# A change to a kernel

A Trainium2 kernel in raw Bass. Each change is traced through the code before it is run; then its result is given, and at the end why.

## The inputs

From the reference program:

~~~python
kernel_name = 'mk_lm_tower_d1_tok_ids512_r4_a87ce0'
~~~

The reference program's inputs, by name, type and shape:

~~~text
x: int32 [16, 128]
L0_tok_emb_2: float32 [25000, 128]
L0_tok_emb_3: float32 [25000, 128]
L0_tok_emb_4: float32 [25000, 128]
L0_tok_proj_w: float32 [128, 384]
L0_tok_proj_b: float32 [128]
L0_attn_Wq: float32 [128, 128]
L0_attn_bq: float32 [128]
L0_attn_Wk: float32 [128, 128]
L0_attn_bk: float32 [128]
L0_attn_Wv: float32 [128, 128]
L0_attn_bv: float32 [128]
L0_attn_Wo: float32 [128, 128]
L0_attn_bo: float32 [128]
L0_ffn_gate_weight: float32 [1, 128, 8]
L0_ffn_experts: float32 [8, 128, 128]
~~~

## The kernel

This version passes the check below. Parts that the changes do not touch are left out, as marked.

~~~python
from contextlib import ExitStack
import concourse.bass as bass
from concourse import mybir
F32 = mybir.dt.float32
BF16 = mybir.dt.bfloat16
F16 = mybir.dt.float16
I32 = mybir.dt.int32
U32 = mybir.dt.uint32
ALU = mybir.AluOpType
ACT = mybir.ActivationFunctionType
AX = mybir.AxisListType
P = 128
T, S, D = 16, 128, 128
H = 8
HD = D // H
NG = 3
VOCAB = 25000
E = 8
CAP = S // E
SUPER = 4
TPS = 4
SPT = P // T
SPS = SPT * TPS
SINKHORN_ITERS = 8
LN_EPS = 1e-5
GATE_EPS = 1e-6
ROUND = float(3 * 2 ** 22)
NO_ROW = float(2 ** 20)
UP = 64.0
WINDOW = 4
W_PROJ = 0
W_V = W_PROJ + NG * D
W_O = W_V + D
W_Q = W_O + D
W_K = W_Q + D
W_GATE = W_K + D
W_BIAS = W_GATE + E
W_ALL = W_BIAS + 4
C_IDENT = 0
C_GROUP = C_IDENT + P
C_COS = C_GROUP + 8
C_SIN = C_COS + T
C_ALL_OF_ROW = C_SIN + T
C_ROW_OF = C_ALL_OF_ROW + P
C_LATER = C_ROW_OF + T
C_SLOT = C_LATER + P
C_ALL = C_SLOT + CAP
class Chain:
    def __init__(self, eng, sem, per=0):
        self.eng, self.sem, self.per, self.n = eng, sem, per, 0
    def begin(self):
        self.n = 0
    def step(self, ins, k=0):
        self.n += 1
        ins.then_inc(self.sem, 1)
        self.eng.wait_ge(self.sem, k * self.per + self.n)
def wait_freed(eng, sem, count):
    if not (isinstance(count, int) and count == 0):
        eng.wait_ge(sem, count)
def lm_layer(nc, x_win, emb_2, emb_3, emb_4, weights, experts, bias_rows, consts, rope, pick, edge, out):
    with ExitStack() as ctx:
        def sb(name, shape, dt=F32):
            return ctx.enter_context(nc.sbuf_tensor(name, shape, dt))
        def sem(name):
            return ctx.enter_context(nc.semaphore(name))
        def halves(name, shape):
            return [sb(name + "_hi", shape, F16), sb(name + "_lo", shape, F16)]
# ... lines 68 to 89 left out
        xn = sb("xn", [P, TPS, D])
# ... lines 91 to 95 left out
        QT = sb("QT", [P, 2, SPS, T], F16)
        KT = halves("KT", [P, SPS, T])
        V1 = halves("V1", [P, TPS, H, HD + 1])
        Qx = sb("Qx", [P, 2, SPS, H, T], F16)
        smax = sb("smax", [P, SPS])
        prob = sb("prob", [P, SPS, T])
        PT = sb("PT", [P, 2, TPS * H, T], F16)
# ... lines 103 to 106 left out
        h2 = sb("h2", [P, TPS, D])
        x2 = sb("x2", [P, TPS, D])
# ... lines 109 to 115 left out
        KA = sb("KA", [P, P])
        KAT = sb("KAT", [P, P])
        R = sb("R", [P, T])
# ... lines 119 to 124 left out
        G = sb("G", [P, P])
# ... lines 126 to 142 left out
        bank = [ctx.enter_context(nc.psum_tensor(f"bank{n}", [P, 512], F32)) for n in range(8)]
        PV, HX, QB, KB, VB, SB, PB = (0, 1), 2, 3, 4, 5, 6, 7
        EMBT = (*PV, QB, KB)
        h2_dram = nc.dram_tensor("h2_scratch", (S * T, D), F32, kind="Internal").ap()
        x2_dram = nc.dram_tensor("x2_scratch", (S * T, D), F32, kind="Internal").ap()
# ... lines 148 to 163 left out
        max_done, rden_done = sem("max_done"), sem("rden_done")
        h_ready, hb_done = sem("h_ready"), sem("hb_done")
        xn_ready, xn_ready_a, xnT_done, xnT_hi, xnT_lo = (
            sem(n) for n in ("xn_ready", "xn_ready_a", "xnT_done", "xnT_hi", "xnT_lo"))
        q_done, k_done, v_done = sem("q_done"), sem("k_done"), sem("v_done")
        q_hi, k_hi, v_hi, q_lo, k_lo, v_lo = (sem(n) for n in ("q_hi", "k_hi", "v_hi", "q_lo", "k_lo", "v_lo"))
        qx_v, qx_a = sem("qx_v"), sem("qx_a")
        scores_done, shifted, probs_ready = sem("scores_done"), sem("shifted"), sem("probs_ready")
        PT_done, PT_hi, PT_lo, px_v, px_a = (sem(n) for n in ("PT_done", "PT_hi", "PT_lo", "px_v", "px_a"))
        pv_done, attn_ready, attnT_done, attnT_hi, attnT_lo = (
            sem(n) for n in ("pv_done", "attn_ready", "attnT_done", "attnT_hi", "attnT_lo"))
        wo_done, h2_ready, x2_ready, x2_ready_a, x2T_done, x2T_hi, x2T_lo = (
            sem(n) for n in ("wo_done", "h2_ready", "x2_ready", "x2_ready_a", "x2T_done", "x2T_hi", "x2T_lo"))
        h2_stored, x2_stored, h2s_in, x2s_in = (sem(n) for n in ("h2_stored", "x2_stored", "h2s_in", "x2s_in"))
        x2s_hi, x2s_lo, exp_scaled, exp_hi, exp_lo = (
# ... lines 179 to 190 left out
            sem(n) for n in ("yT_done", "yT_copied", "y_done", "y_hi", "y_lo", "scat_done", "gated"))
        res_ready = [sem(f"res{c}_ready") for c in range(T // 4)]
        gate_ready, split_done, out_stored = sem("gate_ready"), sem("split_done"), sem("out_stored")
        MASKS_V = 6
        MASKS_QV = 6
        LN_TILES_V = 2
        LN_H, LN_H2, LN_BOTH = slice(0, TPS), slice(TPS, 2 * TPS), slice(0, 2 * TPS)
        CHUNK = 4
        NCH = T // CHUNK
        Y_BANK = (4, 2)
        SCAT_BANK = (5, 0, 1, 5)
        ON_ACT = 1
        class Part:
            def __init__(self, k, n, tiles=(0, TPS), scores_bank=SB, probs_bank=PB):
                self.k, self.n, self.tiles = k, n, range(*tiles)
                self.scores_bank, self.probs_bank = bank[scores_bank], bank[probs_bank]
                self.at = slice(tiles[0] * SPT, tiles[1] * SPT)
                self.cols = slice(tiles[0] * P, tiles[1] * P)
        HALVES = [Part(SUPER - 1, SUPER - 1, (0, 2)), Part(SUPER - 1, SUPER, (2, 4), HX, QB)]
        def parts(k):
            return HALVES if isinstance(k, int) and k == SUPER - 1 else [Part(k, k)]
        def x2T_bank(k):
            return bank[PB if not isinstance(k, int) or k < SUPER - 2 else (VB, KB)[k - SUPER + 2]]
        block = ctx.enter_context(nc.Block())
        @block.sync
        def _(sp):
            sp.dma_start(xi[:, :, :], x_win).then_inc(x_in, 16)
            sp.dma_start(edge_sb[:, :, :], edge).then_inc(x_in, 16)
            sp.dma_start(w_sb[:, :], weights).then_inc(w_in, 16)
            sp.dma_start(rope_h[:, :, :, :], rope).then_inc(rope_in, 16)
            sp.dma_start(c_sb[:, :], consts).then_inc(c_in, 16)
# ... lines 222 to 225 left out
            def store(k, h2_count):
                rows = slice(k * TPS * P, (k + 1) * TPS * P) if isinstance(k, int) else bass.ds(k * (TPS * P), TPS * P)
                sp.wait_ge(h2_ready, h2_count)
                sp.dma_start(h2_dram[rows, :].rearrange("(i p) d -> p i d", p=P), h2[:, :, :]).then_inc(h2_stored, 16)
                sp.wait_ge(x2_ready, k + 1)
                sp.wait_ge(x2_ready_a, k + 1)
                sp.dma_start(x2_dram[rows, :].rearrange("(i p) d -> p i d", p=P), x2[:, :, :]).then_inc(x2_stored, 16)
            with sp.Fori(0, SUPER - 1) as k:
                store(k, k + 1)
            store(SUPER - 1, HALVES[-1].n + 1)
            sp.wait_ge(x2_stored, 16 * SUPER)
            sp.dma_start(x2s[:, :, :], x2_dram.rearrange("(s t) d -> s t d", t=T)).then_inc(x2s_in, 16)
# ... lines 238 to 245 left out
        def _(pool):
            tables = (emb_2, emb_3, emb_4)
            def gather(k):
# ... lines 249 to 251 left out
                for i, n in order:
# ... lines 253 to 260 left out
                    pool.indirect_dma_start(
                        emb[:, i, n, :], None, tables[n],
                        bass.IndirectOffsetOnAxis(ap=idx_all[:, tile, n:n + 1], axis=0),
                        bounds_check=VOCAB - 1, oob_is_err=False).then_inc(gathered[i], 16)
            def add_bo(k):
                pool.wait_ge(h_ready, k + 1)
                pool.tensor_tensor(hb[:, k * TPS:(k + 1) * TPS, :], h[:, :, :],
                                   brow[:, 2:3, :].to_broadcast([P, TPS, D]), ALU.add).then_inc(hb_done, 1)
            pool.memset(emb[:, 0, :, :], 0.0).then_inc(emb_cleared, 1)
            pool.wait_ge(emb_cleared, 1)
# ... lines 271 to 281 left out
            pool.wait_ge(exp_hi, 1)
            pool.tensor_tensor(exp_h[1][:, :, :], exp_sb[:, :, :], exp_h[0][:, :, :], ALU.subtract).then_inc(exp_lo, 1)
            pool.wait_ge(c_in, 16)
            pool.tensor_copy(later_bf[:, :], c_sb[:, C_LATER:C_LATER + P])
            pool.tensor_copy(ident_h[:, :], ident).then_inc(split_done, 1)
            pool.wait_ge(x2s_hi, 1)
            pool.tensor_tensor(x2s_h[1][:, :, :], x2s[:, :, :], x2s_h[0][:, :, :], ALU.subtract).then_inc(x2s_lo, 1)
            pool.wait_ge(h2s_in, 16)
            pool.wait_ge(gated, 1)
# ... lines 291 to 293 left out
        def _(act):
            def guess_rstd(n, cols):
                act.wait_ge(var_ready, n + 1)
                act.activation(log_var[:, cols], var_eps[:, cols], ACT.Ln).then_inc(ln_log, 1)
                act.wait_ge(ln_log, n + 1)
                act.activation(rstd0[:, cols], log_var[:, cols], ACT.Exp, scale=-0.5).then_inc(rstd0_ready, 1)
            def apply(n, cols, src, dst, ready):
                act.wait_ge(shift_ready, n + 1)
                for i in range(LN_TILES_V, TPS):
                    at = cols.start + i
                    ins = act.activation(dst[:, i, :], src[:, i, :], ACT.Identity, bias=shift_by[:, at:at + 1],
                                         scale=rstd[:, at:at + 1])
                ins.then_inc(ready, 1)
            def apply_h2(n, k):
                wait_freed(act, x2_stored, k * 16)
                apply(n, LN_H2, h2, x2, x2_ready_a)
            def embed(k, i):
                act.wait_ge(embT_done, k * TPS + i + 1)
                if not (isinstance(k, int) and k == 0):
                    act.wait_ge(proj_done, (k - 1) * TPS + i + 1)
                act.activation(embT[0][:, i, :], bank[EMBT[i]][:, 0:NG * D], ACT.Copy).then_inc(embT_hi, 1)
            def copy_h(k):
                act.wait_ge(proj_done, TPS * (k + 1))
                wait_freed(act, hb_done, k)
                act.activation(h[:, :, :], bank[HX][:, :].rearrange("p (i d) -> p i d", d=D), ACT.Copy,
                               scale=1 / UP).then_inc(h_ready, 1)
            def copy_xnT(k):
                act.wait_ge(xnT_done, k + 1)
                wait_freed(act, v_done, k)
                act.activation(xnT[0][:, :, :], bank[HX][:, :].rearrange("p (s t) -> p s t", t=T),
                               ACT.Copy).then_inc(xnT_hi, 1)
            def take_q(k):
                act.wait_ge(q_done, k + 1)
                wait_freed(act, qx_v, k)
                act.activation(QT[:, 0, :, :].rearrange("p s t -> p t s"), bank[QB][:, :].rearrange("p (t s) -> p t s", t=T),
                               ACT.Copy).then_inc(q_hi, 1)
            def take_k(k):
                act.wait_ge(k_done, k + 1)
                wait_freed(act, scores_done, k)
                act.activation(KT[0][:, :, :].rearrange("p s t -> p t s"), bank[KB][:, :].rearrange("p (t s) -> p t s", t=T),
                               ACT.Copy).then_inc(k_hi, 1)
            def mask_q(k, g):
                act.wait_ge(q_lo, k + 1)
                act.activation(Qx[:, :, :, g, :], QT[:, :, :, :], ACT.Copy, scale=group[:, g:g + 1]).then_inc(qx_a, 1)
            def take_v(k):
                act.wait_ge(v_done, k + 1)
                wait_freed(act, pv_done, k)
                act.activation(V1[0][:, :, :, 0:HD], bank[VB][:, :].rearrange("p (i g d) -> p i g d", i=TPS, d=HD),
                               ACT.Copy).then_inc(v_hi, 1)
            def exps(k):
                for p in parts(k):
                    act.wait_ge(shifted, p.n + 1)
                    act.activation(prob[:, p.at, :], prob[:, p.at, :], ACT.Exp, scale=1 / UP ** 2).then_inc(probs_ready, 1)
            def take_p(p):
                act.wait_ge(PT_done, p.n + 1)
                wait_freed(act, px_v, p.k)
                act.activation(PT[:, 0, p.at, :], p.probs_bank[:, p.cols].rearrange("p (a t) -> p a t", t=T),
                               ACT.Copy).then_inc(PT_hi, 1)
            def mask_p(p, g):
                act.wait_ge(PT_lo, p.n + 1)
                act.activation(Px[:, :, p.at, g, :], PT[:, :, p.at, :], ACT.Copy, scale=group[:, g:g + 1]).then_inc(px_a, 1)
            def copy_attnT(p):
                act.wait_ge(attnT_done, p.n + 1)
                act.activation(attnT[0][:, p.tiles[0]:p.tiles[-1] + 1, :],
                               p.scores_bank[:, p.cols].rearrange("p (i d) -> p i d", d=D), ACT.Copy).then_inc(attnT_hi, 1)
            def copy_x2T(k):
                act.wait_ge(x2T_done, k + 1)
                dst = x2T[0][:, :, k * SPS:(k + 1) * SPS] if isinstance(k, int) else x2T[0][:, :, bass.ds(k * SPS, SPS)]
                act.activation(dst.rearrange("p t s -> p s t"), x2T_bank(k)[:, :].rearrange("p (s t) -> p s t", t=T),
                               ACT.Copy).then_inc(x2T_hi, 1)
# ... lines 364 to 368 left out
            def take_rope(n, j):
                act.wait_ge(rope_mm, 4 * n + j + 1)
                act.activation((wq_rot, wk_rot)[n][0][:, :, 32 * j:32 * j + 32],
                               bank[4 + j][:, :].rearrange("p (t c) -> p t c", c=32), ACT.Copy,
                               scale=HD ** -0.5 if n == 0 else 1.0).then_inc(rope_hi, 1)
            for j in range(4):
                take_rope(0, j)
# ... lines 376 to 414 left out
            copy_h(2)
            guess_rstd(2, LN_BOTH)
            apply(2, LN_H, h, xn, xn_ready_a)
            exps(1)
            copy_xnT(2)
            def supertile(k, emb_next):
                p = Part(k, k)
                take_p(p)
                apply_h2(k + 1, k - 1)
                mask_p(p, 6)
                take_q(k + 1)
                mask_p(p, 7)
                take_k(k + 1)
                mask_q(k + 1, 6)
                mask_q(k + 1, 7)
                take_v(k + 1)
                copy_x2T(k - 1)
                copy_attnT(p)
                if emb_next:
                    embed(k + 2, 0)
                    embed(k + 2, 1)
                    embed(k + 2, 2)
                    embed(k + 2, 3)
                    copy_h(k + 2)
                guess_rstd(k + 2, LN_BOTH if emb_next else LN_H2)
                if emb_next:
                    apply(k + 2, LN_H, h, xn, xn_ready_a)
                exps(k + 1)
                if emb_next:
                    copy_xnT(k + 2)
            with act.Fori(1, SUPER - 2) as k:
                supertile(k, True)
            supertile(SUPER - 2, False)
            first, second = HALVES
            take_p(first)
            mask_p(first, 6)
            mask_p(first, 7)
            take_p(second)
            mask_p(second, 6)
            mask_p(second, 7)
            apply_h2(SUPER, SUPER - 2)
            copy_x2T(SUPER - 2)
            copy_attnT(first)
            copy_attnT(second)
            act.wait_ge(exp_scaled, 1)
            act.activation(exp_h[0][:, :, :], exp_sb[:, :, :], ACT.Copy).then_inc(exp_hi, 1)
            guess_rstd(SUPER + 1, LN_H2)
            apply_h2(SUPER + 1, SUPER - 1)
            copy_x2T(SUPER - 1)
            act.wait_ge(kaT_done, 1)
            act.activation(KAT[:, :], bank[1][:, 0:P], ACT.Copy).then_inc(kaT_copied, 1)
            act.wait_ge(x2s_in, 16)
            act.activation(x2s_h[0][:, :, :], x2s[:, :, :], ACT.Copy).then_inc(x2s_hi, 1)
            for step in range(NCH + 2):
                if step < NCH:
                    c = step
                    act.wait_ge(xg_done, c + 1)
                    if c >= 2:
# ... lines 473 to 499 left out
        def _(pe):
            def product(dst, w, x, start=True, stop=True):
                pe.matmul(dst, w[0], x[0], start=start, stop=False)
                pe.matmul(dst, w[0], x[1], start=False, stop=False)
                return pe.matmul(dst, w[1], x[0], start=False, stop=stop)
            def bias(dst, n):
                for part in range(2):
                    pe.matmul(dst, mean_of[:, :], brow_h[part][:, n:n + 1, :].to_broadcast([P, TPS, D]),
                              start=(part == 0), stop=False)
            def rope(n, j):
                if n == 1:
                    pe.wait_ge(rope_lo, j + 1)
                rows, w0 = slice(32 * j, 32 * j + 32), (W_Q, W_K)[n]
                product(bank[4 + j][:, :], [w_h[part][rows, w0:w0 + D] for part in range(2)],
                        [rope_h[rows, part, :, :] for part in range(2)]).then_inc(rope_mm, 1)
            def turn(k, i):
                pe.wait_ge(gathered[i], (k + 1) * (16 * NG))
                if i < 2:
                    if not isinstance(k, int) or k > 1:
                        pe.wait_ge(attn_ready, k - 1)
                else:
                    wait_freed(pe, (q_lo, k_lo)[i - 2], k)
                for n in range(NG):
                    ins = pe.transpose(bank[EMBT[i]][:, n * D:(n + 1) * D], emb[:, i, n, :], ident)
                ins.then_inc(embT_done, 1)
            def project(k, i):
                if i == 0:
                    wait_freed(pe, xnT_lo, k)
                    bias(bank[HX][:, :], 0)
                pe.wait_ge(embT_hi, k * TPS + i + 1)
                pe.wait_ge(embT_lo, k * TPS + i + 1)
                for n in range(NG):
                    ins = product(bank[HX][:, i * D:(i + 1) * D],
                                  [embT[part][:, i, n * D:(n + 1) * D] for part in range(2)],
                                  [w_h[part][:, W_PROJ + n * D:W_PROJ + (n + 1) * D] for part in range(2)],
                                  start=False, stop=(i == TPS - 1 and n == NG - 1))
                ins.then_inc(proj_done, 1)
            def transpose_xn(k):
                pe.wait_ge(xn_ready, k + 1)
                pe.wait_ge(xn_ready_a, k + 1)
                for i in range(TPS):
                    ins = pe.transpose(bank[HX][:, i * D:(i + 1) * D], xn[:, i, :], ident)
                ins.then_inc(xnT_done, 1)
            def rotated(n, b, w, done):
                for part in range(2):
                    pe.matmul(bank[b][:, :], b_rotT[part][:, :], pick_sb[:, n, :], start=(part == 0), stop=False)
                for t in range(T):
                    ins = product(bank[b][:, t * SPS:(t + 1) * SPS], [w[part][:, t, :] for part in range(2)],
                                  [xnT[part][:, :, t] for part in range(2)], start=False, stop=(t == T - 1))
                ins.then_inc(done, 1)
            def query(k):
                pe.wait_ge(xnT_hi, k + 1)
                pe.wait_ge(xnT_lo, k + 1)
                rotated(0, QB, wq_rot, q_done)
            def key():
                rotated(1, KB, wk_rot, k_done)
            def value(k):
                wait_freed(pe, v_lo, k)
                bias(bank[VB][:, :], 1)
                for i in range(TPS):
                    ins = product(bank[VB][:, i * D:(i + 1) * D],
                                  [xnT[part][:, i * SPT:(i + 1) * SPT, :].rearrange("p s t -> p (s t)") for part in range(2)],
                                  [w_h[part][:, W_V:W_V + D] for part in range(2)], start=False, stop=(i == TPS - 1))
                ins.then_inc(v_done, 1)
            def scores(k):
                for p in parts(k):
                    scores_part(p)
            def scores_part(p):
                k = p.k
                pe.wait_ge(k_lo, k + 1)
                pe.wait_ge(qx_v, k + 1)
                pe.wait_ge(qx_a, (k + 1) * (H - MASKS_QV))
                wait_freed(pe, attnT_lo, k)
                for s in range(p.at.start, p.at.stop):
                    ins = product(p.scores_bank[:, s * T:(s + 1) * T],
                                  [Qx[:, part, s, :, :].rearrange("p g t -> p (g t)") for part in range(2)],
                                  [KT[part][:, s, :] for part in range(2)])
                ins.then_inc(scores_done, 1)
            def transpose_x2(k):
                pe.wait_ge(x2_ready, k + 1)
                pe.wait_ge(x2_ready_a, k + 1)
                if isinstance(k, int) and k == SUPER - 1:
                    pe.wait_ge(k_lo, SUPER)
                elif isinstance(k, int) and k == SUPER - 2:
                    pe.wait_ge(v_lo, SUPER)
                else:
                    pe.wait_ge(PT_lo, k + 2)
                for i in range(TPS):
                    ins = pe.transpose(x2T_bank(k)[:, i * D:(i + 1) * D], x2[:, i, :], ident)
                ins.then_inc(x2T_done, 1)
            def transpose_prob(p):
                pe.wait_ge(probs_ready, p.n + 1)
                wait_freed(pe, h2_ready, p.k)
                for i in p.tiles:
                    ins = pe.transpose(p.probs_bank[:, i * P:(i + 1) * P],
                                       prob[:, i * SPT:(i + 1) * SPT, :].rearrange("p s t -> p (s t)"), ident)
                ins.then_inc(PT_done, 1)
            def weigh_v(p):
                pe.wait_ge(px_v, p.n + 1)
                pe.wait_ge(px_a, (p.n + 1) * (SPT - MASKS_V))
                pe.wait_ge(v_lo, p.k + 1)
                for i in p.tiles:
                    for g in range(H):
                        at = ((i % 2) * H + g) * (HD + 1)
                        ins = product(bank[PV[i // 2]][:, at:at + HD + 1],
                                      [Px[:, part, i * H + g, :, :].rearrange("p s t -> p (s t)") for part in range(2)],
                                      [V1[part][:, i, g, :] for part in range(2)])
                ins.then_inc(pv_done, 1)
            def transpose_attn(p):
                pe.wait_ge(attn_ready, p.n + 1)
                for i in p.tiles:
                    ins = pe.transpose(p.scores_bank[:, i * D:(i + 1) * D], attn[:, i, :], ident)
                ins.then_inc(attnT_done, 1)
            def project_out(p):
                pe.wait_ge(attnT_hi, p.n + 1)
                pe.wait_ge(attnT_lo, p.n + 1)
                wait_freed(pe, x2T_lo, p.k)
                for i in p.tiles:
                    ins = product(p.probs_bank[:, i * D:(i + 1) * D], [attnT[part][:, i, :] for part in range(2)],
                                  [w_h[part][:, W_O:W_O + D] for part in range(2)])
                ins.then_inc(wo_done, 1)
            pe.wait_ge(w_lo, 1)
            pe.wait_ge(rope_in, 16)
            for j in range(4):
                rope(0, j)
            pe.wait_ge(c_in, 16)
            pe.wait_ge(setup_done, 1)
            pe.wait_ge(rope_lo, 2)
            pe.transpose(bank[VB][0:2 * T, 0:D], b_rot[:, :, :].rearrange("p n t -> p (n t)"), ident).then_inc(brotT_done, 1)
            pe.wait_ge(w_lo, 2)
            for i in range(TPS):
                turn(0, i)
# ... lines 632 to 649 left out
            project(1, 1)
            transpose_prob(Part(0, 0))
            project(1, 2)
            project(1, 3)
# ... lines 654 to 669 left out
            transpose_xn(2)
            def supertile(k, emb_next):
                p = Part(k, k)
                transpose_prob(p)
                query(k + 1)
                key()
                weigh_v(p)
                transpose_x2(k - 1)
                value(k + 1)
                transpose_attn(p)
                if emb_next:
                    turn(k + 2, 0)
                    turn(k + 2, 1)
                    turn(k + 2, 2)
                    turn(k + 2, 3)
                project_out(p)
                if emb_next:
                    project(k + 2, 0)
                    project(k + 2, 1)
                    project(k + 2, 2)
                    project(k + 2, 3)
                scores(k + 1)
                if emb_next:
                    transpose_xn(k + 2)
            with pe.Fori(1, SUPER - 2) as k:
                supertile(k, True)
            supertile(SUPER - 2, False)
            first, second = HALVES
            transpose_prob(first)
            transpose_prob(second)
            transpose_x2(SUPER - 2)
            weigh_v(first)
            weigh_v(second)
            transpose_attn(first)
            project_out(first)
            transpose_attn(second)
            project_out(second)
            transpose_x2(SUPER - 1)
            pe.wait_ge(x2T_hi, SUPER)
            pe.wait_ge(x2T_lo, SUPER)
            for b in range(T):
                ins = product(bank[0][:, b * E:(b + 1) * E], [x2T[part][:, b, :] for part in range(2)],
                              [w_h[part][:, W_GATE:W_GATE + E] for part in range(2)])
            ins.then_inc(logits_done, 1)
            pe.wait_ge(ka_ready, 1)
            pe.wait_ge(r_ready, 1)
            pe.matmul(bank[2][:, 0:T], KA[:, :], R[:, :], start=True, stop=True).then_inc(colsum_done, 1)
            pe.transpose(bank[1][:, 0:P], KA[:, :], ident).then_inc(kaT_done, 1)
            pe.wait_ge(kaT_copied, 1)
            with pe.Fori(0, SINKHORN_ITERS - 1) as n:
                pe.wait_ge(c_ready, n + 1)
                pe.matmul(bank[3][:, 0:T], KAT[:, :], Cj[:, :], start=True, stop=True).then_inc(rowsum_done, 1)
                pe.wait_ge(r_ready, n + 2)
                pe.matmul(bank[2][:, 0:T], KA[:, :], R[:, :], start=True, stop=True).then_inc(colsum_done, 1)
            pe.wait_ge(scaled_ready, 1)
            pe.matmul(bank[3][:, 0:P], scaled[:, :], KAT[:, :], start=True, stop=True).then_inc(rowsumB_done, 1)
            pe.wait_ge(split_done, 1)
            pe.wait_ge(m_ready, 1)
            pe.matmul(bank[4][:, 0:P], later_bf[:, :], M_bf[:, :], start=True, stop=True).then_inc(later_done, 1)
            pe.wait_ge(slot_ready, 1)
            pe.transpose(bank[5][:, 0:P], slot[:, :], ident).then_inc(slotT_done, 1)
# ... lines 731 to 756 left out
            def apply_experts(c):
                pe.wait_ge(xg_hi, c + 1)
                pe.wait_ge(xg_lo, c + 1)
                if c >= 1:
                    pe.wait_ge(yT_copied, c)
                w = CHUNK * CAP
                for e in range(E):
                    ins = product(bank[3][:, e * w:(e + 1) * w], [exp_h[part][:, e, :] for part in range(2)],
                                  [xg[part][:, c % 2, e, :, :] for part in range(2)])
                ins.then_inc(yT_done, 1)
            def turn_y(c):
                pe.wait_ge(yT_copied, c + 1)
                if c >= 2:
                    pe.wait_ge(y_lo, c - 1)
                for b in range(CHUNK):
                    ins = pe.transpose(bank[Y_BANK[c % 2]][:, b * P:(b + 1) * P],
                                       yT[:, c % 2, b, :, :].rearrange("p e j -> p (e j)"), ident)
                ins.then_inc(y_done, 1)
            def scatter(c):
                pe.wait_ge(y_hi, c + 1)
                pe.wait_ge(y_lo, c + 1)
                pe.wait_ge(ohT_copied, c + 1)
                if c == NCH - 1:
                    pe.wait_ge(res_ready[0], 1)
                for b in range(CHUNK):
                    for part in range(2):
                        ins = pe.matmul(bank[SCAT_BANK[c]][:, b * D:(b + 1) * D], onehotT[:, c * CHUNK + b, :],
                                        y[part][:, c % 2, b, :], start=(part == 0), stop=(part == 1))
                ins.then_inc(scat_done, 1)
# ... lines 786 to 795 left out
        def _(dve):
            ids = Chain(dve, ids_step)
            def mod_vocab(v):
                ids.step(dve.tensor_scalar(quot[:, :], v, 1.0 / VOCAB, 0.5 / VOCAB - 0.5, ALU.mult, ALU.add))
                ids.step(dve.tensor_scalar(quot[:, :], quot[:, :], ROUND, -ROUND, ALU.add, ALU.add))
                ids.step(dve.scalar_tensor_tensor(v, quot[:, :], -float(VOCAB), v, ALU.mult, ALU.add))
            def emit(n):
                dve.tensor_tensor(idx_all[:, :, n], gram[:, n, :], edge_sb[:, n, :], ALU.add).then_inc(idx_ready, 1)
            def shift_in(dst, prev, byte):
                ids.step(dve.scalar_tensor_tensor(dst, prev, 64.0, byte, ALU.mult, ALU.add))
# ... lines 806 to 826 left out
            dve.scalar_tensor_tensor(w_h[1][:, :], w_sb[:, 0:W_BIAS], UP, w_h[0][:, :], ALU.mult,
                                     ALU.subtract).then_inc(w_lo, 1)
            dve.wait_ge(brow_in, 16)
            dve.wait_ge(w_hi, 2)
            dve.scalar_tensor_tensor(brow_h[1][:, :, :], brow[:, :, :], UP, brow_h[0][:, :, :], ALU.mult,
                                     ALU.subtract).then_inc(w_lo, 1)
            dve.wait_ge(c_in, 16)
            dve.tensor_copy(slot_no[:, :], c_sb[:, C_SLOT:C_SLOT + CAP])
            for n, scale in ((0, UP * HD ** -0.5), (1, UP)):
                setup.step(dve.tensor_scalar(b_rot[:, n, :], c_sb[:, C_COS:C_COS + T],
                                             w_sb[:, W_BIAS + n:W_BIAS + n + 1], scale, ALU.mult, ALU.mult))
                setup.step(dve.tensor_scalar(rden[:, n, :], c_sb[:, C_SIN:C_SIN + T],
                                             w_sb[:, W_BIAS + 2 + n:W_BIAS + 3 + n], scale, ALU.mult, ALU.mult))
                ins = dve.tensor_tensor(b_rot[:, n, :], b_rot[:, n, :], rden[:, n, :], ALU.add)
            ins.then_inc(setup_done, 1)
            def ln_stats(src, cols):
                for i in range(TPS):
                    ins = dve.bn_stats(stats[:, cols.start + i, :], src[:, i, :])
                return ins
            def ln_variance(n, cols):
                even, odd = stats[:, cols, 1], stats[:, cols, 4]
                dve.wait_ge(ln_step, n * LN_STEPS + 1)
                dve.tensor_tensor(mean[:, cols], even, odd, ALU.add)
                dve.tensor_tensor(mdiff[:, cols], even, odd, ALU.subtract)
                dve.tensor_tensor(var_eps[:, cols], stats[:, cols, 2], stats[:, cols, 5], ALU.add).then_inc(ln_step, 1)
                dve.wait_ge(ln_step, n * LN_STEPS + 2)
                dve.tensor_scalar(mean[:, cols], mean[:, cols], 0.5, None, ALU.mult)
                dve.tensor_scalar(var_eps[:, cols], var_eps[:, cols], 1.0 / D, LN_EPS, ALU.mult, ALU.add)
                dve.scalar_tensor_tensor(mdiff[:, cols], mdiff[:, cols], 0.25, mdiff[:, cols], ALU.mult, ALU.mult)\
                    .then_inc(ln_step, 1)
                dve.wait_ge(ln_step, n * LN_STEPS + 3)
                dve.tensor_tensor(var_eps[:, cols], var_eps[:, cols], mdiff[:, cols], ALU.add).then_inc(var_ready, 1)
            def ln_refine(n, cols):
                dve.wait_ge(rstd0_ready, n + 1)
                dve.scalar_tensor_tensor(nwt[:, cols], rstd0[:, cols], -0.5, rstd0[:, cols], ALU.mult, ALU.mult)\
                    .then_inc(ln_step, 1)
                dve.wait_ge(ln_step, n * LN_STEPS + 4)
                dve.tensor_tensor(nwt[:, cols], nwt[:, cols], var_eps[:, cols], ALU.mult).then_inc(ln_step, 1)
                dve.wait_ge(ln_step, n * LN_STEPS + 5)
                dve.scalar_tensor_tensor(rstd[:, cols], nwt[:, cols], 1.5, rstd0[:, cols], ALU.add, ALU.mult)\
                    .then_inc(ln_step, 1)
                dve.wait_ge(ln_step, n * LN_STEPS + 6)
                dve.scalar_tensor_tensor(shift_by[:, cols], mean[:, cols], -1.0, rstd[:, cols], ALU.mult, ALU.mult)\
                    .then_inc(shift_ready, 1)
            def ln_apply(cols, src, dst, ready):
                for i in range(LN_TILES_V):
                    at = cols.start + i
                    ins = dve.tensor_scalar(dst[:, i, :], src[:, i, :], mean[:, at:at + 1], rstd[:, at:at + 1],
                                            ALU.subtract, ALU.mult)
                ins.then_inc(ready, 1)
            LN_STEPS = 6
            def low(dst, src, hi, hi_ready, count, ready):
                dve.wait_ge(hi_ready, count)
                dve.tensor_tensor(dst, src, hi, ALU.subtract).then_inc(ready, 1)
            def embed(k, i):
                low(embT[1][:, i, :], bank[EMBT[i]][:, 0:NG * D], embT[0][:, i, :], embT_hi, k * TPS + i + 1, embT_lo)
            def stats_h(k):
                dve.wait_ge(h_ready, k + 1)
                ln_stats(h, LN_H).then_inc(ln_step, 1)
            def take_xnT(k):
                low(xnT[1][:, :, :], bank[HX][:, :].rearrange("p (s t) -> p s t", t=T), xnT[0][:, :, :], xnT_hi, k + 1, xnT_lo)
            def take_q(k):
                wait_freed(dve, qx_a, k * (H - MASKS_QV))
                low(QT[:, 1, :, :].rearrange("p s t -> p t s"), bank[QB][:, :].rearrange("p (t s) -> p t s", t=T),
                    QT[:, 0, :, :].rearrange("p s t -> p t s"), q_hi, k + 1, q_lo)
            def mask_q(k, heads):
                dve.wait_ge(q_lo, k + 1)
                wait_freed(dve, scores_done, k)
                for g in heads:
                    ins = dve.tensor_scalar(Qx[:, :, :, g, :], QT[:, :, :, :], group[:, g:g + 1], None, ALU.mult)
                if MASKS_QV - 1 in heads:
                    ins.then_inc(qx_v, 1)
            def take_k(k):
                low(KT[1][:, :, :].rearrange("p s t -> p t s"), bank[KB][:, :].rearrange("p (t s) -> p t s", t=T),
                    KT[0][:, :, :].rearrange("p s t -> p t s"), k_hi, k + 1, k_lo)
            def take_v(k):
                low(V1[1][:, :, :, 0:HD], bank[VB][:, :].rearrange("p (i g d) -> p i g d", i=TPS, d=HD),
                    V1[0][:, :, :, 0:HD], v_hi, k + 1, v_lo)
            def maximum(k):
                for p in parts(k):
                    dve.wait_ge(scores_done, p.n + 1)
                    dve.tensor_reduce(smax[:, p.at], p.scores_bank[:, p.cols].rearrange("p (s t) -> p s t", t=T), AX.X,
                                      ALU.max).then_inc(max_done, 1)
            def subtract_max(k):
                for p in parts(k):
                    dve.wait_ge(max_done, p.n + 1)
                    dve.tensor_tensor(prob[:, p.at, :], p.scores_bank[:, p.cols].rearrange("p (s t) -> p s t", t=T),
                                      smax[:, p.at].unsqueeze(2).to_broadcast([P, p.at.stop - p.at.start, T]),
                                      ALU.subtract).then_inc(shifted, 1)
            def take_p(p):
                wait_freed(dve, px_a, p.k * (SPT - MASKS_V))
                low(PT[:, 1, p.at, :], p.probs_bank[:, p.cols].rearrange("p (a t) -> p a t", t=T), PT[:, 0, p.at, :],
                    PT_hi, p.n + 1, PT_lo)
            def mask_p(p, positions):
                dve.wait_ge(PT_lo, p.n + 1)
                for g in positions:
                    ins = dve.tensor_scalar(Px[:, :, p.at, g, :], PT[:, :, p.at, :], group[:, g:g + 1], None, ALU.mult)
                if MASKS_V - 1 in positions:
                    ins.then_inc(px_v, 1)
            def normalise(p):
                dve.wait_ge(pv_done, p.n + 1)
                pairs = [(n, bank[PV[n]][:, 0:2 * H * (HD + 1)].rearrange("p (a d) -> p a d", d=HD + 1))
                         for n in sorted({i // 2 for i in p.tiles})]
                for n, o in pairs:
                    ins = dve.reciprocal(rden[:, n, :], o[:, :, HD])
                ins.then_inc(rden_done, 1)
                dve.wait_ge(rden_done, p.n + 1)
                for n, o in pairs:
                    ins = dve.tensor_tensor(attn[:, 2 * n:2 * n + 2, :].rearrange("p i (g d) -> p (i g) d", d=HD),
                                            o[:, :, 0:HD], rden[:, n, :].unsqueeze(2).to_broadcast([P, 2 * H, HD]),
                                            ALU.mult)
                ins.then_inc(attn_ready, 1)
            def take_attnT(p):
                tiles = slice(p.tiles[0], p.tiles[-1] + 1)
                low(attnT[1][:, tiles, :], p.scores_bank[:, p.cols].rearrange("p (i d) -> p i d", d=D),
                    attnT[0][:, tiles, :], attnT_hi, p.n + 1, attnT_lo)
            def residual(p):
                k, lo, n = p.k, p.tiles[0], len(p.tiles)
                dve.wait_ge(wo_done, p.n + 1)
                dve.wait_ge(hb_done, k + 1)
                wait_freed(dve, h2_stored, k * 16)
                wait_freed(dve, x2_stored, k * 16)
                src = hb[:, k * TPS + lo:k * TPS + lo + n, :] if isinstance(k, int) else hb[:, bass.ds(k * TPS, TPS), :]
                dve.scalar_tensor_tensor(h2[:, lo:lo + n, :], p.probs_bank[:, p.cols].rearrange("p (i d) -> p i d", d=D),
                                         1 / UP ** 2, src, ALU.mult, ALU.add).then_inc(h2_ready, 1)
            def stats_h2(k, last):
                dve.wait_ge(h2_ready, parts(k)[-1].n + 1)
                ins = ln_stats(h2, LN_H2)
                if last:
                    ins.then_inc(ln_step, 1)
            def take_rope(n, j):
                dve.wait_ge(rope_hi, 4 * n + j + 1)
                w = (wq_rot, wk_rot)[n]
                dve.scalar_tensor_tensor(w[1][:, :, 32 * j:32 * j + 32],
                                         bank[4 + j][:, :].rearrange("p (t c) -> p t c", c=32),
                                         HD ** -0.5 if n == 0 else 1.0,
                                         w[0][:, :, 32 * j:32 * j + 32], ALU.mult, ALU.subtract).then_inc(rope_lo, 1)
            for j in range(4):
                take_rope(0, j)
            dve.wait_ge(brotT_hi, 1)
            dve.tensor_tensor(b_rotT[1][0:2 * T, :], bank[VB][0:2 * T, 0:D], b_rotT[0][0:2 * T, :],
                              ALU.subtract).then_inc(brotT_lo, 1)
            for i in range(TPS):
                embed(0, i)
            stats_h(0)
            ln_variance(0, LN_H)
            take_rope(1, 0)
            ln_refine(0, LN_H)
            ln_apply(LN_H, h, xn, xn_ready)
            for j in range(1, 4):
                take_rope(1, j)
            def take_x2T(k):
                cols = slice(k * SPS, (k + 1) * SPS) if isinstance(k, int) else bass.ds(k * SPS, SPS)
                low(x2T[1][:, :, cols].rearrange("p t s -> p s t"), x2T_bank(k)[:, :].rearrange("p (s t) -> p s t", t=T),
                    x2T[0][:, :, cols].rearrange("p t s -> p s t"), x2T_hi, k + 1, x2T_lo)
            take_xnT(0)
            take_q(0)
            mask_q(0, (0, 1))
            mask_q(0, (2, 3))
            mask_q(0, (4, 5))
            take_k(0)
            take_v(0)
            embed(1, 0)
            embed(1, 1)
            embed(1, 2)
            embed(1, 3)
            maximum(0)
            subtract_max(0)
            take_p(Part(0, 0))
            stats_h(1)
            ln_variance(1, LN_H)
            mask_p(Part(0, 0), (0, 1))
            ln_refine(1, LN_H)
            ln_apply(LN_H, h, xn, xn_ready)
            mask_p(Part(0, 0), (2, 3))
            mask_p(Part(0, 0), (4, 5))
            take_xnT(1)
            take_q(1)
            mask_q(1, (0, 1))
            mask_q(1, (2, 3))
            mask_q(1, (4, 5))
            normalise(Part(0, 0))
            take_k(1)
            take_attnT(Part(0, 0))
            embed(2, 0)
            embed(2, 1)
            embed(2, 2)
            embed(2, 3)
            residual(Part(0, 0))
            stats_h2(0, False)
            stats_h(2)
            ln_variance(2, LN_BOTH)
            maximum(1)
            ln_refine(2, LN_BOTH)
            ln_apply(LN_H, h, xn, xn_ready)
            subtract_max(1)
            ln_apply(LN_H2, h2, x2, x2_ready)
            def supertile(k, emb_next):
                p = Part(k, k)
                take_v(k)
                take_xnT(k + 1)
                take_p(p)
                mask_p(p, (0, 1))
                mask_p(p, (2, 3))
                mask_p(p, (4, 5))
                take_q(k + 1)
                mask_q(k + 1, (0, 1))
                mask_q(k + 1, (2, 3))
                mask_q(k + 1, (4, 5))
                normalise(p)
                take_k(k + 1)
                take_x2T(k - 1)
                take_attnT(p)
                if emb_next:
                    embed(k + 2, 0)
                    embed(k + 2, 1)
                    embed(k + 2, 2)
                    embed(k + 2, 3)
                residual(p)
                stats_h2(k, not emb_next)
                if emb_next:
                    stats_h(k + 2)
                ln_variance(k + 2, LN_BOTH if emb_next else LN_H2)
                maximum(k + 1)
                if not emb_next:
                    subtract_max(k + 1)
                ln_refine(k + 2, LN_BOTH if emb_next else LN_H2)
                if emb_next:
                    ln_apply(LN_H, h, xn, xn_ready)
                    subtract_max(k + 1)
                ln_apply(LN_H2, h2, x2, x2_ready)
            with dve.Fori(1, SUPER - 2) as k:
                supertile(k, True)
            supertile(SUPER - 2, False)
            first, second = HALVES
            take_v(SUPER - 1)
            take_p(first)
            mask_p(first, (0, 1))
            mask_p(first, (2, 3))
            mask_p(first, (4, 5))
            take_p(second)
            mask_p(second, (0, 1))
            mask_p(second, (2, 3))
            mask_p(second, (4, 5))
            normalise(first)
            normalise(second)
            take_attnT(first)
            take_x2T(SUPER - 2)
            take_attnT(second)
            residual(first)
            residual(second)
            stats_h2(SUPER - 1, True)
            ln_variance(SUPER + 1, LN_H2)
            ln_refine(SUPER + 1, LN_H2)
            ln_apply(LN_H2, h2, x2, x2_ready)
            take_x2T(SUPER - 1)
            sink = Chain(dve, sink_step, per=1)
            dve.wait_ge(logits_done, 1)
            dve.tensor_scalar(KA[:, :], bank[0][:, 0:P], 1 / UP, GATE_EPS, ALU.mult, ALU.max).then_inc(ka_ready, 1)
            with dve.Fori(0, SINKHORN_ITERS - 1) as n:
                sink.begin()
                dve.wait_ge(colsum_done, n + 1)
                sink.step(dve.reciprocal(cinv16[:, :], bank[2][:, 0:T]), n)
                dve.tensor_tensor(Cj[:, :], cinv16[:, :], row_of, ALU.mult).then_inc(c_ready, 1)
                dve.wait_ge(rowsum_done, n + 1)
                dve.reciprocal(R[:, :], bank[3][:, 0:T]).then_inc(r_ready, 1)
            tk = Chain(dve, top_step)
# ... lines 1094 to 1100 left out
            tk.step(dve.scalar_tensor_tensor(G[:, :], KAT[:, :], cinv[:, 0:1], rinv[:, :], ALU.mult, ALU.mult))
            tk.step(dve.max(top[:, 0, :], G[:, :]))
            tk.step(dve.match_replace(G1[:, :], top[:, 0, :], G[:, :], -1.0))
            tk.step(dve.max(top[:, 1, :], G1[:, :]))
            tk.step(dve.match_replace(G2[:, :], top[:, 1, :], G1[:, :], -1.0))
            dve.tensor_scalar(M_bf[:, :], G2[:, :], 0.0, None, ALU.is_lt).then_inc(m_ready, 1)
            dve.wait_ge(m_ready, 1)
            tk.step(dve.tensor_tensor_scan(pos[:, :], M_bf[:, :], M_bf[:, :], 0.0, ALU.add, ALU.max))
            dve.wait_ge(later_done, 1)
            tk.step(dve.scalar_tensor_tensor(win[:, :], bank[4][:, 0:P], 0.0, M_bf[:, :], ALU.is_equal, ALU.mult))
# ... lines 1111 to 1114 left out
            def one_hot(c):
                n = CHUNK * E
                dve.tensor_tensor(onehot[:, c * CHUNK:(c + 1) * CHUNK, :, :].rearrange("p b e j -> p (b e) j"),
                                  slotT[:, c * n:(c + 1) * n].unsqueeze(2).to_broadcast([P, n, CAP]),
                                  slot_no[:, :].unsqueeze(1).to_broadcast([P, n, CAP]), ALU.is_equal).then_inc(onehot_ready, 1)
            one_hot(0)
            dve.wait_ge(slotT_done, 2)
# ... lines 1122 to 1158 left out
    half = HD // 2
# ... lines 1160 to 1189 left out
def kernel(x, L0_tok_emb_2, L0_tok_emb_3, L0_tok_emb_4, L0_tok_proj_w, L0_tok_proj_b, L0_attn_Wq, L0_attn_bq,
# ... lines 1191 to 1194 left out
    def swap_halves(b):
        return np.asarray(b).reshape(H, 2, HD // 2)[:, ::-1].reshape(D)
# ... lines 1197 to 1214 left out
    args = [nc.dram_tensor(n, a.shape, mybir.dt.from_np(a.dtype), kind="ExternalInput").ap() for n, a in arrays.items()]
    args.append(nc.dram_tensor("out", (T, S, D), F32, kind="ExternalOutput").ap())
# ... lines 1217 to 1219 left out
~~~

## The check

Each version is built for the chip and then run in the instruction-level simulator with its race detector on. The run must end, and the outputs must be finite and agree with the reference within bounds. A version can fail by a data race, a semaphore race, a deadlock, NaN or inf, wrong values, a read of memory that it has not written, or a refusal by the build. The simulator fills memory that was never written with NaN and refuses most reads of bytes that still belong to an earlier tile.

## Change 1, to the kernel above

~~~diff
--- before.py
+++ after.py
@@ -203,6 +203,7 @@
         class Part:
             def __init__(self, k, n, tiles=(0, TPS), scores_bank=SB, probs_bank=PB):
                 self.k, self.n, self.tiles = k, n, range(*tiles)
+                self.last = isinstance(k, int) and k >= SUPER - 2 and tiles[1] == TPS
                 self.scores_bank, self.probs_bank = bank[scores_bank], bank[probs_bank]
                 self.at = slice(tiles[0] * SPT, tiles[1] * SPT)
                 self.cols = slice(tiles[0] * P, tiles[1] * P)
@@ -447,14 +448,14 @@
             supertile(SUPER - 2, False)
             first, second = HALVES
             take_p(first)
+            take_p(second)
             mask_p(first, 6)
             mask_p(first, 7)
-            take_p(second)
             mask_p(second, 6)
             mask_p(second, 7)
             apply_h2(SUPER, SUPER - 2)
+            copy_attnT(first)
             copy_x2T(SUPER - 2)
-            copy_attnT(first)
             copy_attnT(second)
             act.wait_ge(exp_scaled, 1)
             act.activation(exp_h[0][:, :, :], exp_sb[:, :, :], ACT.Copy).then_inc(exp_hi, 1)
@@ -613,7 +614,7 @@
             def project_out(p):
                 pe.wait_ge(attnT_hi, p.n + 1)
                 pe.wait_ge(attnT_lo, p.n + 1)
-                wait_freed(pe, x2T_lo, p.k)
+                wait_freed(pe, x2T_lo, min(p.k, SUPER - 2) if isinstance(p.k, int) else p.k)
                 for i in p.tiles:
                     ins = product(p.probs_bank[:, i * D:(i + 1) * D], [attnT[part][:, i, :] for part in range(2)],
                                   [w_h[part][:, W_O:W_O + D] for part in range(2)])
@@ -697,10 +698,10 @@
             first, second = HALVES
             transpose_prob(first)
             transpose_prob(second)
-            transpose_x2(SUPER - 2)
             weigh_v(first)
             weigh_v(second)
             transpose_attn(first)
+            transpose_x2(SUPER - 2)
             project_out(first)
             transpose_attn(second)
             project_out(second)
@@ -839,8 +840,8 @@
                                              w_sb[:, W_BIAS + 2 + n:W_BIAS + 3 + n], scale, ALU.mult, ALU.mult))
                 ins = dve.tensor_tensor(b_rot[:, n, :], b_rot[:, n, :], rden[:, n, :], ALU.add)
             ins.then_inc(setup_done, 1)
-            def ln_stats(src, cols):
-                for i in range(TPS):
+            def ln_stats(src, cols, tiles=range(TPS)):
+                for i in tiles:
                     ins = dve.bn_stats(stats[:, cols.start + i, :], src[:, i, :])
                 return ins
             def ln_variance(n, cols):
@@ -902,17 +903,15 @@
             def take_v(k):
                 low(V1[1][:, :, :, 0:HD], bank[VB][:, :].rearrange("p (i g d) -> p i g d", i=TPS, d=HD),
                     V1[0][:, :, :, 0:HD], v_hi, k + 1, v_lo)
-            def maximum(k):
-                for p in parts(k):
-                    dve.wait_ge(scores_done, p.n + 1)
-                    dve.tensor_reduce(smax[:, p.at], p.scores_bank[:, p.cols].rearrange("p (s t) -> p s t", t=T), AX.X,
-                                      ALU.max).then_inc(max_done, 1)
-            def subtract_max(k):
-                for p in parts(k):
-                    dve.wait_ge(max_done, p.n + 1)
-                    dve.tensor_tensor(prob[:, p.at, :], p.scores_bank[:, p.cols].rearrange("p (s t) -> p s t", t=T),
-                                      smax[:, p.at].unsqueeze(2).to_broadcast([P, p.at.stop - p.at.start, T]),
-                                      ALU.subtract).then_inc(shifted, 1)
+            def maximum(p):
+                dve.wait_ge(scores_done, p.n + 1)
+                dve.tensor_reduce(smax[:, p.at], p.scores_bank[:, p.cols].rearrange("p (s t) -> p s t", t=T), AX.X,
+                                  ALU.max).then_inc(max_done, 1)
+            def subtract_max(p):
+                dve.wait_ge(max_done, p.n + 1)
+                dve.tensor_tensor(prob[:, p.at, :], p.scores_bank[:, p.cols].rearrange("p (s t) -> p s t", t=T),
+                                  smax[:, p.at].unsqueeze(2).to_broadcast([P, p.at.stop - p.at.start, T]),
+                                  ALU.subtract).then_inc(shifted, 1)
             def take_p(p):
                 wait_freed(dve, px_a, p.k * (SPT - MASKS_V))
                 low(PT[:, 1, p.at, :], p.probs_bank[:, p.cols].rearrange("p (a t) -> p a t", t=T), PT[:, 0, p.at, :],
@@ -949,10 +948,10 @@
                 src = hb[:, k * TPS + lo:k * TPS + lo + n, :] if isinstance(k, int) else hb[:, bass.ds(k * TPS, TPS), :]
                 dve.scalar_tensor_tensor(h2[:, lo:lo + n, :], p.probs_bank[:, p.cols].rearrange("p (i d) -> p i d", d=D),
                                          1 / UP ** 2, src, ALU.mult, ALU.add).then_inc(h2_ready, 1)
-            def stats_h2(k, last):
-                dve.wait_ge(h2_ready, parts(k)[-1].n + 1)
-                ins = ln_stats(h2, LN_H2)
-                if last:
+            def stats_h2(p):
+                dve.wait_ge(h2_ready, p.n + 1)
+                ins = ln_stats(h2, LN_H2, p.tiles)
+                if p.last:
                     ins.then_inc(ln_step, 1)
             def take_rope(n, j):
                 dve.wait_ge(rope_hi, 4 * n + j + 1)
@@ -990,8 +989,8 @@
             embed(1, 1)
             embed(1, 2)
             embed(1, 3)
-            maximum(0)
-            subtract_max(0)
+            maximum(Part(0, 0))
+            subtract_max(Part(0, 0))
             take_p(Part(0, 0))
             stats_h(1)
             ln_variance(1, LN_H)
@@ -1013,16 +1012,17 @@
             embed(2, 2)
             embed(2, 3)
             residual(Part(0, 0))
-            stats_h2(0, False)
+            stats_h2(Part(0, 0))
             stats_h(2)
             ln_variance(2, LN_BOTH)
-            maximum(1)
+            maximum(Part(1, 1))
             ln_refine(2, LN_BOTH)
             ln_apply(LN_H, h, xn, xn_ready)
-            subtract_max(1)
+            subtract_max(Part(1, 1))
             ln_apply(LN_H2, h2, x2, x2_ready)
             def supertile(k, emb_next):
                 p = Part(k, k)
+                following = Part(k + 1, k + 1)
                 take_v(k)
                 take_xnT(k + 1)
                 take_p(p)
@@ -1042,40 +1042,46 @@
                     embed(k + 2, 1)
                     embed(k + 2, 2)
                     embed(k + 2, 3)
+                if not emb_next:
+                    take_v(k + 1)
                 residual(p)
-                stats_h2(k, not emb_next)
+                stats_h2(p)
                 if emb_next:
                     stats_h(k + 2)
                 ln_variance(k + 2, LN_BOTH if emb_next else LN_H2)
-                maximum(k + 1)
+                if emb_next:
+                    maximum(following)
+                    ln_refine(k + 2, LN_BOTH)
+                    ln_apply(LN_H, h, xn, xn_ready)
+                    subtract_max(following)
+                    ln_apply(LN_H2, h2, x2, x2_ready)
                 if not emb_next:
-                    subtract_max(k + 1)
-                ln_refine(k + 2, LN_BOTH if emb_next else LN_H2)
-                if emb_next:
-                    ln_apply(LN_H, h, xn, xn_ready)
-                    subtract_max(k + 1)
-                ln_apply(LN_H2, h2, x2, x2_ready)
+                    for half in HALVES:
+                        maximum(half)
+                        subtract_max(half)
             with dve.Fori(1, SUPER - 2) as k:
                 supertile(k, True)
             supertile(SUPER - 2, False)
             first, second = HALVES
-            take_v(SUPER - 1)
             take_p(first)
+            take_p(second)
             mask_p(first, (0, 1))
             mask_p(first, (2, 3))
             mask_p(first, (4, 5))
-            take_p(second)
             mask_p(second, (0, 1))
             mask_p(second, (2, 3))
             mask_p(second, (4, 5))
+            ln_refine(SUPER, LN_H2)
+            ln_apply(LN_H2, h2, x2, x2_ready)
             normalise(first)
             normalise(second)
             take_attnT(first)
+            take_attnT(second)
             take_x2T(SUPER - 2)
-            take_attnT(second)
             residual(first)
+            stats_h2(first)
             residual(second)
-            stats_h2(SUPER - 1, True)
+            stats_h2(second)
             ln_variance(SUPER + 1, LN_H2)
             ln_refine(SUPER + 1, LN_H2)
             ln_apply(LN_H2, h2, x2, x2_ready)
~~~

### Trace

**Step 1. Hunks in order.**
- `Part` gains `last`: Python bool, true for k ≥ 2 as an int with `tiles[1] == TPS`.
- ACT tail: `take_p(second)` goes before the masks of `first`; `copy_attnT(first)` goes before `copy_x2T(2)`. Touches PT, banks 7/3, 6/5, and PT_hi, attnT_hi, x2T_hi.
- PE `project_out`: the x2T_lo count becomes min(k, 2) for int k.
- PE tail: `transpose_x2(2)` moves behind `transpose_attn(first)`. Touches bank 5 and x2T_done.
- `ln_stats` takes a tile range; `stats_h2` takes a Part.
- `maximum` and `subtract_max` take a Part. Touches smax, prob, max_done, shifted.
- Call sites for parts 0 and 1 are renamed.
- DVE `supertile`: `following` is new; `take_v(3)` moves before `residual(2)`; max and subtract run per half; `ln_refine(4)` and the x2 apply leave for the tail.
- DVE tail: both `take_p` first, then masks, LN 4, `normalise`, both `take_attnT`, `take_x2T(2)`; h2 statistics are split by half.

**Step 2. Names and construction.** Does `Part(k + 1, k + 1)` work in the loop? There `following` goes only to `maximum` and `subtract_max`, which do not read `last`, and slices use `tiles`. `half` is local to the DVE `supertile`. `HALVES` is built before the block. `min(...)` runs only when `isinstance(p.k, int)` holds. Nothing is undefined.

**Step 3. x2T_lo count.** `take_x2T(0)` and `take_x2T(1)` raise it to 1 and 2 inside the supertiles. For k=0 there is no wait, the loop trip uses k=1, and k=2 uses 2. Both halves now use 2, where 3 stood before. What did 3 protect? `project_out(first)` writes bank 7 and `second` writes bank 3. `x2T_bank(2)` is bank 5, so the only transposed x2 data in bank 7 are those of k=0 and 1. Count 2 covers them, and `take_p` has read both banks before `px_v` allows `weigh_v`. The lower count exposes nothing.

**Step 4. Does the tail form a cycle?** PE order: prob first, prob second, weigh first, weigh second, attn first, x2(2), out first, attn second, out second, x2(3).
- prob needs probs_ready 4 and 5 and h2_ready 3. ACT's `exps(3)` needs shifted 4 and 5, which DVE gives at the end of `supertile(2)`. `guess_rstd(4)` before it needs var_ready 5, produced before `maximum`.
- ACT `take_p(first/second)` needs PT_done 4/5 and px_v 3. DVE's matching calls need PT_hi 4/5 and px_a 6. Neither needs a mask of the last supertile. Masks then need PT_lo 4/5.
- DVE runs `ln_refine(4)` (rstd0_ready 5 already due), then `ln_apply`, giving shift_ready 5 and x2_ready 3. ACT's `apply_h2(4, 2)` gives x2_ready_a 3.
- `normalise(first)` needs pv_done 4 and gives attn_ready 4; PE transposes into bank 6. `transpose_x2(2)` has x2_ready 3, x2_ready_a 3 and v_lo 4.
- ACT `copy_attnT(first)` needs attnT_done 4, then `copy_x2T(2)` needs x2T_done 3: both already issued by PE.
- DVE `take_attnT(first)` gives attnT_lo 4, then `take_attnT(second)` waits for attnT_hi 5. That needs attnT_done 5, behind `project_out(first)` on PE, whose waits are attnT_hi 4, attnT_lo 4 and x2T_lo 2. With 3 this would close a cycle, because `take_x2T(2)` is later on DVE; with 2 it opens.
- `take_x2T(2)` needs x2T_hi 3; the residuals need wo_done 4 and 5, and x2_stored 48, for which SP needs x2_ready 3 and x2_ready_a 3.
Every wait has an earlier producer.

**Step 5. `take_v(3)` earlier.** Needs v_hi 4: ACT's `take_v(3)` after v_done 4 and pv_done 3. PE runs `weigh_v(2)` and `value(3)` before `transpose_attn(2)`; `value(3)` needs v_lo 3 from `take_v(2)`, first on DVE. Is V1[1] overwritten under `weigh_v(2)`? The chain pv_done 3, v_hi 4, DVE write orders it. ACT's `take_v` stands before its `copy_attnT(2)`, and DVE's `residual(2)` waits on work that does not need DVE in between. No wait loops back.

**Step 6. Bank overlaps.** `transpose_x2(2)` writes bank 5 after v_lo 4, which follows ACT's read as well. While DVE subtracts from bank 6 for attnT first, ACT may read bank 5. For attnT second, DVE reads bank 2 after attnT_hi 5, so after ACT's read of it. ACT's `take_p(second)` on bank 3 may overlap DVE's `take_p(first)` on bank 7. `residual(first)` reads bank 7 after wo_done 4, while PE writes bank 2, 3 or 4. `transpose_x2(3)` into bank 4 holds k_lo 4. During `maximum(first)` and its subtraction on bank 6, PE writes bank 2. The PSUM page of the Trainium skill asks for guards by bank and quadrant; each same-bank pair here carries a semaphore.

**Step 7. Softmax halves.** `maximum(first)` waits scores_done 4, the subtraction max_done 4; second uses 5 and 5. smax and prob slices are disjoint. The first prob write over tile 2's probabilities follows PE's `transpose_prob(2)`, which precedes `scores(3)` in PE's order, where matmuls complete in program order.

**Step 8. ln_step arithmetic.** Each n adds 6. For n=4, `stats_h2(Part(2, 2))` has last True, giving 25, then variance 26 and 27, and the later refine 28, 29, 30; nothing between touches ln_step. For n=5, `first` has `tiles[1] == 2` and adds none; `second` gives 31, as `ln_variance(5)` awaits. Are the statistics of tiles 0 and 1 visible? They precede the incrementing bn_stats on DVE's FIFO queue with a residual and a semaphore wait on h2_ready 5 between. `stats_h2(first)` reads tiles 0–1 after h2_ready 4; second after 5. All four slots are written.

**Step 9. Late LN 4 against reuse.** Are h2, x2 and the LN columns still safe? `ln_apply` writes x2 after `residual(2)` waited x2_stored 32 and after `take_x2T(1)`. Nothing rewrites LN_H2 columns between variance 4 and refine 4. `residual(first)` rewrites h2 only after h2_stored 48 and x2_stored 48; the latter follows x2_ready_a 3, so ACT has finished reading h2, rstd and shift_by. Later `ln_apply(5)` rewrites x2 after `take_x2T(2)`, hence after PE's transpose; ACT's `apply_h2(5, 3)` follows its own `copy_x2T(2)`. rstd0 for n=5 is written only after var_ready 6, later than refine 4.

**Step 10. PT, Px and attnT.** PT halves are disjoint. Px from tile 2 was released by pv_done 3, seen by DVE in `normalise(2)` and by ACT in `take_v(3)`. attnT halves are disjoint, and attnT_done 4 follows `project_out(2)`. The final logits await x2T_hi 4 and x2T_lo 4, covering the delayed `take_x2T(2)`.

**Step 11. Weighing.** No certain or possible fault remains. The riskiest change is the earlier `take_attnT(second)` with the lowered release, closed by `min(p.k, SUPER - 2)` together with banks 7 and 3 being distinct from bank 5. The left-out lines on these queues are unchanged. The forecast is a pass.

Verdict before the run: it passes the check (chance of passing: 92 in 100).

### Result

The version passed the check.

## Why change 1 passed

A near version deadlocked:

~~~text
DeadlockException: Deadlock detected!
simulate(): machine quiescent with 31 timeline(s) still parked — deadlock:
  core 0 I-2306: parked on SemWait { wait: SyncWait { sync_type: semaphore, id: 173, ant_name: Some("x2T_lo"), wait_mode: sem_ge_imm, wait_value: Some(3), wait_reg: None }, receive_overhead_ns: 29 }
  core 0 I-277: parked on SemWait { wait: SyncWait { sync_type: semaphore, id: 181, ant_name: Some("exp_hi"), wait_mode: sem_ge_imm, wait_value: Some(1), wait_reg: None }, receive_overhead_ns: 35 }
[cut]
~~~

From that version to this one:

~~~diff
--- before.py
+++ after.py
@@ -615,5 +615,5 @@
                 pe.wait_ge(attnT_hi, p.n + 1)
                 pe.wait_ge(attnT_lo, p.n + 1)
-                wait_freed(pe, x2T_lo, p.k)
+                wait_freed(pe, x2T_lo, min(p.k, SUPER - 2) if isinstance(p.k, int) else p.k)
                 for i in p.tiles:
                     ins = product(p.probs_bank[:, i * D:(i + 1) * D], [attnT[part][:, i, :] for part in range(2)],
~~~

The change moves DVE's `take_x2T(SUPER - 2)` behind `take_attnT(second)`. `take_attnT(second)` waits for `attnT_hi` 5, and ACT gives that only after `attnT_done` 5. PE issues `transpose_attn(second)` behind `project_out(first)`. If `project_out(first)` waits for `x2T_lo` 3, it waits for `take_x2T(2)`, which stands behind the very call that needs PE to go on.

The near version has exactly that count, `wait_freed(pe, x2T_lo, p.k)` with p.k = 3. Its message shows one instruction parked on `x2T_lo` with wait value 3, likely `project_out(first)`. The one on `exp_hi` is likely Pool's, since ACT's `exp_h[0]` copy stands behind `copy_attnT(second)`.

`min(p.k, SUPER - 2)` asks for 2, which `take_x2T(1)` has already given in `supertile(2)`. The lower count frees nothing too early. `project_out` writes bank 7 for `first` and bank 3 for `second`, while `x2T_bank(2)` is bank 5. Bank 7 held transposed x2 only for k = 0 and 1, and count 2 covers both.

The rule comes from the code: a release wait need count no further than the last reader of the bank being written, and the work it counts may not stand behind the waiter's own later work. In the kernel before the change a count of 3 was harmless, because `take_x2T(2)` stood before `take_attnT(second)`.

The trace in hindsight. The forecast was right. Step 4 decided it: it named the cycle that count 3 would close, the one the near version's run then showed, and step 3 showed by banks 7, 3 and 5 that count 2 is enough. The recounts hold: `x2T_lo` 2, `attnT_hi` 5, `px_a` 6, `ln_step` 25 to 31, `x2_stored` 48. No step that carries the forecast is false, but step 6 is too wide where it lets PE write bank 2, 3 or 4 while `residual(first)` reads bank 7: bank 2 is finished before `take_attnT(second)`, and bank 4 waits for `x2_ready` 4, so only bank 3 is possible. The pass settles the checker's view of the delayed LN 4 apply, the split statistics and the bank pairs of step 6; on the chip they are not run. Step 11 took the left-out lines as unchanged, which the diff supports.

To carry over. When a consumer is moved later on one engine, recheck each wait that counts it on another engine for a cycle, and derive the smallest safe count from the bank the waiter really writes.
